# A change to a kernel

A Trainium2 kernel in raw Bass. Each change is traced through the code before it is run; then its result is given, and at the end why.

## The inputs

From the reference program:

~~~python
kernel_name = 'mk_prb_d1_jaxref_r8_c1e1c4'
~~~

The reference program's inputs, by name, type and shape:

~~~text
L0_attn_x: float32 [4, 512, 128]
L0_attn_Wq: float32 [128, 128]
L0_attn_Wk: float32 [128, 128]
L0_attn_Wv: float32 [128, 128]
L0_attn_Wo: float32 [128, 128]
L0_attn_W_down_kv: float32 [128, 32]
L0_attn_W_up_k: float32 [32, 128]
L0_attn_W_up_v: float32 [32, 128]
L0_ffn_Wr: float32 [8, 128]
L0_ffn_br: float32 [8]
L0_ffn_W1: float32 [8, 512, 128]
L0_ffn_b1: float32 [8, 512]
L0_ffn_W2: float32 [8, 128, 512]
L0_ffn_b2: float32 [8, 128]
L0_ffn_ln_w: float32 [128]
L0_ffn_ln_b: float32 [128]
~~~

## The kernel

This version passes the check below.

~~~python
import concourse.bass as bass
from concourse import mybir
from contextlib import ExitStack
fp32 = mybir.dt.float32
bf16 = mybir.dt.bfloat16
i32 = mybir.dt.int32
ALU = mybir.AluOpType
ACT = mybir.ActivationFunctionType
AX = mybir.AxisListType
P = 128
B, S, D = 4, 512, 128
HEADS, HD = 16, 8
LATENT = 32
EXPERTS, F = 8, 512
QT = S // P
TILES = B * QT
PAIRS = B * HEADS
FC = F // P
CLAMP = 10000.0
SCALE = 1.0 / (float(D) ** 0.5 + 1e-8)
SLOTS = 2
SAFE = 64.0
GROUP = 4
GROUPS = PAIRS // GROUP
UNITS = 2 * PAIRS
QUADS = UNITS // GROUP
PARTS = 3
PRODUCTS = [(0, 0), (0, 1), (1, 0), (0, 2), (2, 0), (1, 1)]
VW = HD + 1
def build(nc, x, wq, wk, wv, wo, w_down, w_up_k, w_up_v, w_router, b_router, w1, b1, w2, b2, ln_w, ln_b,
          decay, identity, fold, mend, head_ones, out):
    with ExitStack() as ctx:
        def sb(name, shape, dt=fp32):
            return ctx.enter_context(nc.sbuf_tensor(name, shape, dt))
        def sem(name):
            return ctx.enter_context(nc.semaphore(name))
        x_sb = sb("x_sb", [P, TILES, D])
        xn = x_sb
        xnT = sb("xnT", [D, TILES * P])
        wq_sb, wk_sb, wv_sb, wo_sb = (sb(n, [D, D]) for n in ("wq_sb", "wk_sb", "wv_sb", "wo_sb"))
        wq_cols = sb("wq_cols", [D, D])
        wdown_sb = sb("wdown_sb", [D, LATENT])
        wup_sb = sb("wup_sb", [LATENT, 2, D])
        wkvT_sb = sb("wkvT_sb", [D, D])
        wlatT_sb = sb("wlatT_sb", [LATENT, D])
        wrec_sb = sb("wrec_sb", [D, 2, D])
        wr_sb = sb("wr_sb", [EXPERTS, D])
        wrT_sb = sb("wrT_sb", [D, EXPERTS])
        rows_sb = sb("rows_sb", [1, EXPERTS + 2 * D])
        rows_bc = sb("rows_bc", [P, EXPERTS + 2 * D])
        ones_row = sb("ones_row", [1, P])
        b1_sb = sb("b1_sb", [EXPERTS * FC, P])
        b1T_sb = sb("b1T_sb", [P, EXPERTS * FC])
        b2_sb = sb("b2_sb", [EXPERTS, D])
        w_raw = sb("w_raw", [P, 2, EXPERTS * FC, P])
        w1_sb, w2_sb = w_raw[:, 0], w_raw[:, 1]
        probs_fast = w_raw[:].rearrange("p a b c -> p (a b c)").rearrange("p (q g n) -> p q g n", q=2, g=GROUP)
        w1T = sb("w1T", [D, EXPERTS * FC, P])
        w2T = sb("w2T", [P, EXPERTS * FC, D])
        ident = sb("ident", [P, P])
        stats = sb("stats", [P, TILES, 6])
        mv = sb("mv", [P, TILES, 2])
        std = sb("std", [P, TILES])
        rstd = sb("rstd", [P, TILES])
        newton = sb("newton", [P, 3, TILES])
        logits = sb("logits", [P, TILES, EXPERTS])
        rank = sb("rank", [P, TILES, EXPERTS])
        first = sb("first", [P, TILES, EXPERTS])
        second = sb("second", [P, TILES, EXPERTS])
        pick = sb("pick", [P, TILES, EXPERTS])
        top = sb("top", [P, 8, TILES])
        cw = sb("cw", [P, TILES, EXPERTS])
        qT_sb = sb("qT_sb", [D, TILES * P])
        kT_sb = sb("kT_sb", [D, TILES * P])
        v_sb = sb("v_sb", [P, TILES, HEADS, VW])
        attn = qT_sb[:].rearrange("p (t h d) -> p t h d", t=TILES, h=HEADS)
        fold_sb = sb("fold_sb", [P, 2, S])
        mend_sb = [sb(f"mend_sb{half}", [P, 2, (2 * half + 2) * P]) for half in range(2)]
        ones_f = sb("ones_f", [P, HEADS])
        ones_b = sb("ones_b", [P, HEADS], bf16)
        squares = sb("squares", [P, 2, S], bf16)
        square_sums = sb("square_sums", [P, 2 * B])
        finite = sb("finite", [P, 2 * B])
        all_finite = sb("all_finite", [P, 1])
        norm_max = sb("norm_max", [HEADS, B, 2])
        bound = sb("bound", [HEADS, B])
        bound_max = sb("bound_max", [HEADS, 1])
        verdict = sb("verdict", [1, 4])
        flag = sb("flag", [1, 1], i32)
        folded = sb("folded", [P, S])
        parts = sb("parts", [P, 2, PARTS, S], bf16)
        out_heads = sb("out_heads", [P, S])
        inv_fast = sb("inv_fast", [P, QT, GROUP, 1])
        stacked = sb("stacked", [P, 2, 2, HEADS, S], bf16)
        q_rows, k_rows = stacked[:, 0], stacked[:, 1]
        words = stacked[:].rearrange("p a b h s -> p (a b h s)").bitcast(fp32)
        spot = [0]
        def over(n, size, part=P):
            a = words[0:part, spot[0]:spot[0] + n * size].rearrange("p (n s) -> p n s", n=n)
            spot[0] += n * size
            return a
        decay_sb = over(QT, S)
        q_head, k_head = over(SLOTS, S, HD), over(SLOTS, S, HD)
        clipped, decayed, probs, probsT = (over(SLOTS, S) for _ in range(4))
        spot[0] = 0
        hidden = over(2 * FC, S).rearrange("p (a c) s -> p a c s", a=2)
        cwT = over(TILES, P, EXPERTS)
        x_again = over(TILES, D)
        z = over(TILES, D)
        row_max = sb("row_max", [P, SLOTS])
        neg_max = sb("neg_max", [P, SLOTS])
        row_sum = sb("row_sum", [P, SLOTS])
        inv_sum = sb("inv_sum", [P, SLOTS])
        acc = xn
        attnT = kT_sb[:].rearrange("p (t f) -> p t f", t=TILES)
        ps = ctx.enter_context(nc.psum_tensor("ps", [P, 8, 512], fp32))
        q_scr = nc.dram_tensor("q_scr", (PAIRS, HD, S), fp32, kind="Internal").ap()
        k_scr = nc.dram_tensor("k_scr", (PAIRS, HD, S), fp32, kind="Internal").ap()
        x_in = [sem(f"x_in{b}") for b in range(B)]
        small_in, w1_in, w2_in, decay_in = sem("small_in"), sem("w1_in"), sem("w2_in"), sem("decay_in")
        scratch_out, stored = sem("scratch_out"), sem("stored")
        head_in = [sem(f"head_in{u}") for u in range(SLOTS)]
        dve, gen_step = sem("dve_step"), sem("gen_step")
        ones_set, kv_sum, var_ready, std_ready, xn_ready = (
            sem(n) for n in ("ones_set", "kv_sum", "var_ready", "std_ready", "xn_ready"))
        prep_psum, prep_copied = sem("prep_psum"), sem("prep_copied")
        xnT_psum, xnT_ready = sem("xnT_psum"), sem("xnT_ready")
        wT_psum, wT_ready = sem("wT_psum"), sem("wT_ready")
        proj_psum, qk_ready, v_ready, logits_ready = (
            sem(n) for n in ("proj_psum", "qk_ready", "v_ready", "logits_ready"))
        gap_ready, gap_exp = sem("gap_ready"), sem("gap_exp")
        scores_ready, scores_read, max_ready, probs_ready = (
            sem(n) for n in ("scores_ready", "scores_read", "max_ready", "probs_ready"))
        probsT_psum, probsT_ready, attn_psum, attn_read = (
            sem(n) for n in ("probsT_psum", "probsT_ready", "attn_psum", "attn_read"))
        cw_ready, cwT_psum, cwT_ready, bias_psum, acc_ready = (
            sem(n) for n in ("cw_ready", "cwT_psum", "cwT_ready", "bias_psum", "acc_ready"))
        x_back = sem("x_back")
        const_in, zeroed, v_ones = sem("const_in"), sem("zeroed"), sem("v_ones")
        squares_ready, norms_psum, norms_read, checks_ready, checks_psum, flag_ready = (
            sem(n) for n in ("squares_ready", "norms_psum", "norms_read", "checks_ready", "checks_psum", "flag_ready"))
        parts_ready = sem("parts_ready")
        rows_in = [sem(f"rows_in{u}") for u in range(2)]
        pool_step = sem("pool_step")
        fast_scores, fast_fixed, fast_probs, fast_used, fast_out, fast_heads, fast_outT, fast_done = (
            sem(n) for n in ("fast_scores", "fast_fixed", "fast_probs", "fast_used", "fast_out", "fast_heads",
                             "fast_outT", "fast_done"))
        fast_step, after_step = sem("fast_step"), sem("after_step")
        hidden_psum, hidden_ready, y_psum, y_read = (
            sem(n) for n in ("hidden_psum", "hidden_ready", "y_psum", "y_read"))
        attnT_psum, attnT_ready, wo_psum, z_var, z_std, out_ready = (
            sem(n) for n in ("attnT_psum", "attnT_ready", "wo_psum", "z_var", "z_std", "out_ready"))
        w_groups = 2 * EXPERTS
        def head_rows(ap, b):
            return ap[:, b * S:(b + 1) * S]
        def split(eng, waiter, then, b, sides):
            waiter.wait_ge(const_in, 48)
            for side in sides:
                kept = (qT_sb, kT_sb)[side]
                buf = folded[:]
                waiter.wait_ge(qk_ready, 2 * b + side + 1)
                if b:
                    waiter.wait_ge(rows_in[(b - 1) % 2], len(PRODUCTS) * 2 * 16 * ((b - 1) // 2 + 1))
                then(eng.tensor_tensor(buf, kept[:, b * S:(b + 1) * S], fold_sb[:, side, :], ALU.mult))
                then(eng.tensor_copy(parts[:, side, 0, :], buf), parts_ready)
                then(eng.tensor_tensor(buf, buf, parts[:, side, 0, :], ALU.subtract))
                then(eng.tensor_copy(parts[:, side, 1, :], buf), parts_ready)
                then(eng.tensor_tensor(parts[:, side, 2, :], buf, parts[:, side, 1, :],
                                       ALU.subtract), parts_ready)
        block = ctx.enter_context(nc.Block())
        @block.gpsimd
        def _(pool):
            steps = [0]
            def then(ins, signal=None):
                if signal is None:
                    steps[0] += 1
                    ins.then_inc(pool_step, 1)
                    pool.wait_ge(pool_step, steps[0])
                else:
                    ins.then_inc(signal, 1)
                    done[0] += 1
                    pool.wait_ge(signal, done[0])
            done = [2 * PARTS]
            nc.gpsimd.memset(stacked[:], 0.0).then_inc(zeroed, 1)
            nc.gpsimd.memset(v_sb[:, :, :, HD:VW], 1.0).then_inc(v_ones, 1)
            pool.wait_ge(parts_ready, 2 * PARTS)
            split(nc.gpsimd, pool, then, 1, (0, 1))
            pool.wait_ge(flag_ready, 1)
            fast = pool.value_load(flag[0:1, 0:1], min_val=0, max_val=1)
            with pool.If(fast == 1):
                for b in range(2, B):
                    split(nc.gpsimd, pool, then, b, (0, 1))
        @block.sync
        def _(sp):
            for b in range(B):
                sp.dma_start(x_sb[:, b * QT:(b + 1) * QT, :],
                             x[b].rearrange("(t p) d -> p t d", p=P)).then_inc(x_in[b], 16)
            for dst, src in ((ident[:], identity), (wk_sb[:], wk), (wv_sb[:], wv), (wq_sb[:], wq),
                             (wdown_sb[:], w_down), (wup_sb[:, 0, :], w_up_k), (wup_sb[:, 1, :], w_up_v),
                             (wr_sb[:], w_router), (wo_sb[:], wo),
                             (b1_sb[:], b1.rearrange("e (c p) -> (e c) p", p=P)), (b2_sb[:], b2),
                             (rows_sb[0:1, 0:EXPERTS], b_router.rearrange("(a n) -> a n", a=1)),
                             (rows_sb[0:1, EXPERTS:EXPERTS + D], ln_w.rearrange("(a n) -> a n", a=1)),
                             (rows_sb[0:1, EXPERTS + D:], ln_b.rearrange("(a n) -> a n", a=1)), (ones_f[:], head_ones)):
                sp.dma_start(dst, src).then_inc(small_in, 16)
            sp.dma_start(fold_sb[:], fold).then_inc(const_in, 16)
            for half in range(2):
                sp.dma_start(mend_sb[half][:], mend[2 * half * P:(2 * half + 2) * P, 0:(2 * half + 2) * P]
                             .rearrange("(t p) q -> p t q", p=P)).then_inc(const_in, 16)
            sp.dma_start(w1_sb, w1.rearrange("e (c p) h -> p (e c) h", p=P)).then_inc(w1_in, 16)
            sp.dma_start(w2_sb.rearrange("p (e c) f -> p e (c f)", c=FC),
                         w2.rearrange("e h f -> h e f")).then_inc(w2_in, 16)
            sp.wait_ge(zeroed, 1)
            def stack_rows(b):
                for side in range(2):
                    for part in range(PARTS):
                        sp.wait_ge(parts_ready, (b * 2 + side) * PARTS + part + 1)
                        for n, product in enumerate(PRODUCTS):
                            if product[side] == part:
                                sp.dma_start(stacked[n * HD:(n + 1) * HD, side, b % 2, :, :],
                                             parts[:, side, part, :]).then_inc(rows_in[b % 2], 16)
            stack_rows(0)
            stack_rows(1)
            sp.wait_ge(flag_ready, 1)
            fast = sp.value_load(flag[0:1, 0:1], min_val=0, max_val=1)
            for b in range(2):
                sp.wait_ge(rows_in[b], len(PRODUCTS) * 2 * 16)
            with sp.If(fast == 1):
                for b in range(2, B):
                    sp.wait_ge(fast_scores, (b - 1) * UNITS // B)
                    stack_rows(b)
            with sp.Else():
                sp.dma_start(decay_sb, decay.rearrange("(t p) k -> p t k", p=P)).then_inc(decay_in, 16)
                for sc, src in ((q_scr, qT_sb), (k_scr, kT_sb)):
                    for b in range(B):
                        sp.dma_start(sc[b * HEADS:(b + 1) * HEADS].rearrange("h d s -> d h s"),
                                     head_rows(src, b)).then_inc(scratch_out, 16)
                sp.wait_ge(scratch_out, 2 * B * 16)
                def load_head(pair, u):
                    sp.dma_start(q_head[:, u:u + 1, :], q_scr[bass.ds(pair, 1)].rearrange("a d s -> d a s")).then_inc(head_in[u], 16)
                    sp.dma_start(k_head[:, u:u + 1, :], k_scr[bass.ds(pair, 1)].rearrange("a d s -> d a s")).then_inc(head_in[u], 16)
                for u in range(SLOTS):
                    load_head(u, u)
                with sp.Fori(0, PAIRS // SLOTS - 1) as m:
                    n = m * SLOTS
                    for u in range(SLOTS):
                        sp.wait_ge(scores_ready, (n + (u + 1)) * QT)
                        load_head(n + (SLOTS + u), u)
            sp.wait_ge(cwT_psum, 1)
            for b in range(B):
                sp.dma_start(x_again[:, b * QT:(b + 1) * QT, :], x[b].rearrange("(t p) d -> p t d", p=P)).then_inc(x_back, 16)
            for t in range(TILES):
                sp.wait_ge(out_ready, t + 1)
                sp.dma_start(out[t // QT, (t % QT) * P:(t % QT + 1) * P, :], z[:, t, :]).then_inc(stored, 16)
            sp.wait_ge(stored, TILES * 16)
        @block.tensor
        def _(pe):
            pe.wait_ge(small_in, 15 * 16)
            pe.wait_ge(ones_set, 1)
            nc.tensor.transpose(ps[:, 0, 0:EXPERTS], wr_sb[:], ident[0:EXPERTS, 0:EXPERTS])
            nc.tensor.transpose(ps[:, 0, 8:40], b1_sb[:], ident[0:32, 0:32]).then_inc(prep_psum, 1)
            nc.tensor.matmul(ps[:, 1, 0:EXPERTS + 2 * D], ones_row[:], rows_sb[:], start=True, stop=True).then_inc(prep_psum, 1)
            pe.wait_ge(kv_sum, 1)
            nc.tensor.transpose(ps[:, 2, 0:D], wk_sb[:], ident[:]).then_inc(prep_psum, 1)
            pe.wait_ge(prep_copied, 3)
            nc.tensor.matmul(ps[0:LATENT, 3, 0:D], wdown_sb[:], wkvT_sb[:], start=True, stop=True).then_inc(prep_psum, 1)
            pe.wait_ge(prep_copied, 4)
            nc.tensor.matmul(ps[:, 5, 0:2 * D], wlatT_sb[:], wup_sb[:].rearrange("l a d -> l (a d)"),
                             start=True, stop=True).then_inc(prep_psum, 1)
            pe.wait_ge(prep_copied, 5)
            for b in range(B):
                pe.wait_ge(xn_ready, (b + 1) * QT)
                for t in range(QT):
                    last = nc.tensor.transpose(ps[:, b, t * P:(t + 1) * P], xn[:, b * QT + t, :], ident[:])
                last.then_inc(xnT_psum, 1)
            def norms(b):
                pe.wait_ge(squares_ready, 2 * (b + 1))
                if b:
                    pe.wait_ge(norms_read, b)
                for side in range(2):
                    last = nc.tensor.matmul(ps[0:HEADS, side, :], ones_b[:], squares[:, side, :], start=True, stop=True)
                last.then_inc(norms_psum, 1)
            for b in range(B):
                tok = slice(b * S, (b + 1) * S)
                pe.wait_ge(xnT_ready, b + 1)
                if b:
                    pe.wait_ge(qk_ready, 2 * b)
                    pe.wait_ge(v_ready, b)
                    pe.wait_ge(logits_ready, b)
                nc.tensor.matmul(ps[:, 4, :], wq_cols[:], xnT[:, tok], start=True, stop=True)
                nc.tensor.matmul(ps[:, 5, :], wrec_sb[:, 0, :], xnT[:, tok], start=True, stop=True)
                for t in range(QT):
                    tile = xnT[:, (b * QT + t) * P:(b * QT + t + 1) * P]
                    nc.tensor.matmul(ps[:, 6, t * D:(t + 1) * D], tile, wrec_sb[:, 1, :], start=True, stop=True)
                for t in range(QT):
                    tile = xnT[:, (b * QT + t) * P:(b * QT + t + 1) * P]
                    last = nc.tensor.matmul(ps[:, 7, t * EXPERTS:(t + 1) * EXPERTS], tile, wrT_sb[:], start=True, stop=True)
                last.then_inc(proj_psum, 1)
                if b:
                    norms(b - 1)
            norms(B - 1)
            pe.wait_ge(checks_ready, 1)
            nc.tensor.transpose(ps[0:1, 2, 0:P], all_finite[:], ident[:])
            nc.tensor.transpose(ps[0:1, 2, P:P + HEADS], bound_max[:], ident[0:HEADS, 0:HEADS]).then_inc(checks_psum, 1)
            for g in range(w_groups):
                src, loaded = (w1_sb, w1_in) if g < EXPERTS else (w2_sb, w2_in)
                pe.wait_ge(loaded, 16)
                if g == 0:
                    pe.wait_ge(norms_read, B)
                    pe.wait_ge(flag_ready, 1)
                if g >= 4:
                    pe.wait_ge(wT_ready, g - 3)
                for c in range(FC):
                    last = nc.tensor.transpose(ps[:, g % 4, c * P:(c + 1) * P],
                                               src[:, (g % EXPERTS) * FC + c, :], ident[:])
                last.then_inc(wT_psum, 1)
            pe.wait_ge(wT_ready, w_groups)
            pe.wait_ge(qk_ready, 2 * B)
            pe.wait_ge(v_ready, B)
            fast = pe.value_load(flag[0:1, 0:1], min_val=0, max_val=1)
            with pe.If(fast == 1):
                def scores(n):
                    group, half, g = n // (2 * GROUP), n // GROUP % 2, n % GROUP
                    b, h = divmod(group * GROUP + g, HEADS)
                    if n % (UNITS // B) == 0:
                        pe.wait_ge(rows_in[b % 2], (b // 2 + 1) * len(PRODUCTS) * 2 * 16)
                    if n >= 2:
                        pe.wait_ge(fast_probs, n - 1)
                    for k in range(2):
                        keys = (2 * half + k) * P
                        last = nc.tensor.matmul(ps[:, 2 * (n % 2) + k, :], k_rows[:, b % 2, h, keys:keys + P],
                                                q_rows[:, b % 2, h, :], start=True, stop=True)
                    last.then_inc(fast_scores, 1)
                def outputs(quad, k):
                    group, half = divmod(quad, 2)
                    tile = 2 * half + k
                    if k == 0:
                        pe.wait_ge(fast_probs, (quad + 1) * GROUP)
                    if tile == 0 and group:
                        pe.wait_ge(fast_heads, group)
                    for g in range(GROUP):
                        b, h = divmod(group * GROUP + g, HEADS)
                        last = nc.tensor.matmul(ps[32 * g:32 * g + VW, 4, :], v_sb[:, b * QT + tile, h, :],
                                                probs_fast[:, quad % 2, g, k * S:(k + 1) * S],
                                                start=(tile == 0), stop=(tile == QT - 1))
                    if k == 1:
                        last.then_inc(fast_used, 1)
                def turn(group):
                    pe.wait_ge(fast_heads, group + 1)
                    if group:
                        pe.wait_ge(fast_done, group)
                    for t in range(QT):
                        last = nc.tensor.transpose(ps[:, 5, t * P:(t + 1) * P], out_heads[:, t * P:(t + 1) * P], ident[:])
                    last.then_inc(fast_outT, 1)
                pe.wait_ge(v_ones, 1)
                scores(0)
                scores(1)
                for n in range(2, UNITS + 4):
                    if n < UNITS:
                        scores(n)
                    quad, at = divmod(n - 1 - GROUP, GROUP)
                    if 0 <= quad < QUADS and at < 2:
                        outputs(quad, at)
                    if quad >= 1 and quad % 2 == 0 and at == 2:
                        turn(quad // 2 - 1)
                turn(GROUPS - 1)
                pe.wait_ge(fast_done, GROUPS)
            with pe.Else():
                def scores(pair, u, t):
                    s = t % SLOTS
                    nc.tensor.matmul(ps[:, s, :], q_head[:, u, t * P:(t + 1) * P], k_head[:, u, :],
                                     start=True, stop=True).then_inc(scores_ready, 1)
                def transposes(s):
                    for k in range(QT):
                        last = nc.tensor.transpose(ps[:, 2 + s, k * P:(k + 1) * P], probs[:, s, k * P:(k + 1) * P], ident[:])
                    last.then_inc(probsT_psum, 1)
                def outputs(b, h, s):
                    for k in range(QT):
                        last = nc.tensor.matmul(ps[:, 4 + s, 0:HD], probsT[:, s, k * P:(k + 1) * P],
                                                v_sb[:, bass.ds(b * QT + k, 1), bass.ds(h, 1), 0:HD], start=(k == 0), stop=(k == QT - 1))
                    last.then_inc(attn_psum, 1)
                with pe.Fori(0, B) as b, pe.Fori(0, HEADS // SLOTS) as m:
                    n = b * HEADS + m * SLOTS
                    for u in range(SLOTS):
                        pe.wait_ge(head_in[u], (n * 16 + 32))
                        for t in range(QT):
                            s = t % SLOTS
                            step = (n + u) * QT + t
                            if u or t >= SLOTS:
                                pe.wait_ge(scores_read, step - 1)
                            else:
                                pe.wait_ge(scores_read, (n + u) * QT + (t - t % SLOTS))
                            scores(n + u, u, t)
                            pe.wait_ge(probs_ready, step + 1)
                            transposes(s)
                            pe.wait_ge(probsT_ready, step + 1)
                            outputs(b, m * SLOTS + u, s)
                pe.wait_ge(attn_read, PAIRS * QT)
            pe.wait_ge(cw_ready, 1)
            for g in range(4):
                for t in range(4):
                    last = nc.tensor.transpose(ps[0:EXPERTS, g, t * P:(t + 1) * P], cw[:, g * 4 + t, :], ident[:])
            last.then_inc(cwT_psum, 1)
            pe.wait_ge(cwT_ready, 1)
            for g in range(4):
                for t in range(4):
                    last = nc.tensor.matmul(ps[:, g, t * D:(t + 1) * D], cwT[:, g * 4 + t, :], b2_sb[:], start=True, stop=True)
            last.then_inc(bias_psum, 1)
            pe.wait_ge(acc_ready, 1)
            with pe.Fori(0, B) as b:
                for e in range(EXPERTS):
                    for c in range(FC):
                        pe.wait_ge(hidden_ready, b * (EXPERTS * FC) + max(e - 1, 0) * FC + (c + 1 if e else 0))
                        nc.tensor.matmul(ps[:, c, :], w1T[:, e * FC + c, :], xnT[:, bass.ds(b * S, S)],
                                         start=True, stop=True).then_inc(hidden_psum, 1)
                    pe.wait_ge(hidden_ready, b * (EXPERTS * FC) + (e + 1) * FC)
                    pe.wait_ge(y_read, b * EXPERTS + max(e - 1, 0))
                    for c in range(FC):
                        for t in range(QT):
                            last = nc.tensor.matmul(ps[:, 4 + e % 2, t * D:(t + 1) * D],
                                                    hidden[:, e % 2, c, t * P:(t + 1) * P], w2T[:, e * FC + c, :],
                                                    start=(c == 0 and t == 0), stop=(c == FC - 1 and t == QT - 1),
                                                    skip_group_check=True)
                    last.then_inc(y_psum, 1)
            for b in range(B):
                for t in range(QT):
                    last = nc.tensor.transpose(ps[:, b, t * P:(t + 1) * P],
                                               attn[:, b * QT + t, :, :].rearrange("p h d -> p (h d)"), ident[:])
                last.then_inc(attnT_psum, 1)
            pe.wait_ge(y_read, B * EXPERTS)
            for b in range(B):
                pe.wait_ge(attnT_ready, b + 1)
                for t in range(QT):
                    last = nc.tensor.matmul(ps[:, 4 + b, t * D:(t + 1) * D], attnT[:, b * QT + t, :], wo_sb[:],
                                            start=True, stop=True)
                last.then_inc(wo_psum, 1)
        @block.scalar
        def _(act):
            act.wait_ge(var_ready, 1)
            nc.scalar.activation(std[:], newton[:, 0, :], ACT.Sqrt).then_inc(std_ready, 1)
            for b in range(B):
                act.wait_ge(xnT_psum, b + 1)
                nc.scalar.copy(xnT[:, b * S:(b + 1) * S], ps[:, b, :]).then_inc(xnT_ready, 1)
            for b in range(B):
                tok = slice(b * S, (b + 1) * S)
                act.wait_ge(proj_psum, b + 1)
                if b:
                    act.wait_ge(norms_psum, b)
                for side, (kept, scale) in enumerate(((qT_sb, SCALE), (kT_sb, 1.0))):
                    nc.scalar.activation(squares[:, side, :], ps[:, 4 + side, :], ACT.Square, scale=scale,
                                         accum_out=square_sums[:, 2 * b + side:2 * b + side + 1]).then_inc(squares_ready, 1)
                    nc.scalar.mul(kept[:, tok], ps[:, 4 + side, :], scale).then_inc(qk_ready, 1)
            for g in range(0, w_groups):
                dst = w1T if g < EXPERTS else w2T
                act.wait_ge(wT_psum, g + 1)
                nc.scalar.copy(dst[:, (g % EXPERTS) * FC:(g % EXPERTS + 1) * FC, :],
                               ps[:, g % 4, :].rearrange("p (c f) -> p c f", c=FC)).then_inc(wT_ready, 1)
            act.wait_ge(gap_ready, 1)
            nc.scalar.activation(top[:, 5, :], top[:, 4, :], ACT.Exp).then_inc(gap_exp, 1)
            act.wait_ge(flag_ready, 1)
            fast = act.value_load(flag[0:1, 0:1], min_val=0, max_val=1)
            with act.If(fast == 1):
                for n in range(UNITS):
                    quad, g = divmod(n, GROUP)
                    act.wait_ge(fast_fixed, n + 1)
                    if quad >= 2 and g == 0:
                        act.wait_ge(fast_used, quad - 1)
                    nc.scalar.activation(probs_fast[:, quad % 2, g, :].rearrange("p (k q) -> p k q", k=2),
                                         ps[:, 2 * (n % 2):2 * (n % 2) + 2, :], ACT.Exp).then_inc(fast_probs, 1)
            with act.Else():
                with act.Fori(0, PAIRS) as n:
                    for t in range(QT):
                        s = t % SLOTS
                        step = n * QT + t
                        act.wait_ge(max_ready, step + 1)
                        nc.scalar.activation(probs[:, s, :], decayed[:, s, :], ACT.Exp, bias=neg_max[:, s:s + 1],
                                             accum_out=row_sum[:, s:s + 1]).then_inc(probs_ready, 1)
                        act.wait_ge(probsT_psum, step + 1)
                        nc.scalar.copy(probsT[:, s, :], ps[:, 2 + s, :]).then_inc(probsT_ready, 1)
            with act.Fori(0, B) as b:
                for e in range(EXPERTS):
                    act.wait_ge(y_psum, b * EXPERTS + max(e - 1, 0))
                    for c in range(FC):
                        act.wait_ge(hidden_psum, b * (EXPERTS * FC) + (e * FC + c + 1))
                        nc.scalar.activation(hidden[:, e % 2, c, :], ps[:, c, :], ACT.Gelu,
                                             bias=b1T_sb[:, e * FC + c:e * FC + c + 1]).then_inc(hidden_ready, 1)
            for b in range(B):
                act.wait_ge(attnT_psum, b + 1)
                nc.scalar.copy(attnT[:, b * QT:(b + 1) * QT, :], ps[:, b, :].rearrange("p (t f) -> p t f", t=QT)).then_inc(attnT_ready, 1)
            act.wait_ge(z_var, 1)
            nc.scalar.activation(std[:], newton[:, 0, :], ACT.Sqrt).then_inc(z_std, 1)
        @block.vector
        def _(v):
            steps = [0]
            split_done = [0]
            def then(ins, signal=None):
                if signal is None:
                    steps[0] += 1
                    ins.then_inc(dve, 1)
                    v.wait_ge(dve, steps[0])
                else:
                    ins.then_inc(signal, 1)
                    split_done[0] += 1
                    v.wait_ge(signal, split_done[0])
            def refine_rstd(var, eps, waits, signal, done):
                then(nc.vector.tensor_scalar(newton[:, 0, :], var, eps, None, ALU.add))
                nc.vector.tensor_copy(newton[:, 1, :], newton[:, 0, :]).then_inc(signal, 1)
                v.wait_ge(done, 1)
                then(nc.vector.reciprocal(rstd[:], std[:]))
                then(nc.vector.tensor_tensor(newton[:, 2, :], rstd[:], rstd[:], ALU.mult))
                then(nc.vector.tensor_tensor(newton[:, 2, :], newton[:, 2, :], newton[:, 0, :], ALU.mult))
                then(nc.vector.tensor_scalar(newton[:, 2, :], newton[:, 2, :], -0.5, 1.5, ALU.mult, ALU.add))
                then(nc.vector.tensor_tensor(rstd[:], rstd[:], newton[:, 2, :], ALU.mult))
            nc.vector.memset(ones_row[:], 1.0).then_inc(ones_set, 1)
            then(nc.vector.memset(ps[:, 4, :], 0.0))
            for e in range(EXPERTS):
                last = nc.vector.memset(rank[:, :, e:e + 1], float(EXPERTS - e))
            then(last)
            for b in range(B):
                v.wait_ge(x_in[b], 16)
                for t in range(b * QT, (b + 1) * QT):
                    last = nc.vector.bn_stats(stats[:, t, :], x_sb[:, t, :])
            then(last)
            for t in range(TILES):
                last = nc.vector.bn_aggr(mv[:, t, :], stats[:, t, :])
            then(last)
            refine_rstd(mv[:, :, 1], 1e-5, None, var_ready, std_ready)
            for t in range(TILES):
                nc.vector.tensor_scalar(xn[:, t, :], x_sb[:, t, :], mv[:, t, 0:1], rstd[:, t:t + 1],
                                        ALU.subtract, ALU.mult).then_inc(xn_ready, 1)
            v.wait_ge(small_in, 15 * 16)
            nc.vector.tensor_tensor(wk_sb[:], wk_sb[:], wv_sb[:], ALU.add).then_inc(kv_sum, 1)
            then(nc.vector.tensor_copy(wq_cols[:].rearrange("p (d h) -> p d h", h=HEADS),
                                       wq_sb[:].rearrange("p (h d) -> p d h", d=HD)))
            then(nc.vector.tensor_copy(ones_b[:], ones_f[:]))
            v.wait_ge(prep_psum, 1)
            nc.vector.tensor_copy(wrT_sb[:], ps[:, 0, 0:EXPERTS])
            nc.vector.tensor_copy(b1T_sb[:], ps[:, 0, 8:40]).then_inc(prep_copied, 1)
            v.wait_ge(prep_psum, 2)
            nc.vector.tensor_copy(rows_bc[:], ps[:, 1, 0:EXPERTS + 2 * D]).then_inc(prep_copied, 1)
            v.wait_ge(prep_psum, 3)
            nc.vector.tensor_copy(wkvT_sb[:], ps[:, 2, 0:D]).then_inc(prep_copied, 1)
            v.wait_ge(prep_psum, 4)
            nc.vector.tensor_copy(wlatT_sb[:], ps[0:LATENT, 3, 0:D]).then_inc(prep_copied, 1)
            v.wait_ge(prep_psum, 5)
            then(nc.vector.tensor_copy(wrec_sb[:, 0, :].rearrange("p (d h) -> p d h", h=HEADS),
                                       ps[:, 5, 0:D].rearrange("p (h d) -> p d h", d=HD)))
            nc.vector.tensor_copy(wrec_sb[:, 1, :], ps[:, 5, D:2 * D]).then_inc(prep_copied, 1)
            def norm_maxima(b):
                v.wait_ge(norms_psum, b + 1)
                nc.vector.tensor_reduce(norm_max[:, b, :], ps[0:HEADS, 0:2, :], AX.X, ALU.max).then_inc(norms_read, 1)
            def check_range():
                v.wait_ge(squares_ready, 2 * B)
                then(nc.vector.tensor_scalar(finite[:], square_sums[:], 1e30, None, ALU.is_le))
                v.wait_ge(norms_read, B)
                then(nc.vector.tensor_reduce(all_finite[:], finite[:], AX.X, ALU.min))
                then(nc.vector.tensor_tensor(bound[:], norm_max[:, :, 0], norm_max[:, :, 1], ALU.mult))
                nc.vector.tensor_reduce(bound_max[:], bound[:], AX.X, ALU.max).then_inc(checks_ready, 1)
                v.wait_ge(checks_psum, 1)
                then(nc.vector.tensor_reduce(verdict[:, 0:1], ps[0:1, 2, 0:P], AX.X, ALU.min))
                then(nc.vector.tensor_reduce(verdict[:, 1:2], ps[0:1, 2, P:P + HEADS], AX.X, ALU.max))
                then(nc.vector.tensor_scalar(verdict[:, 2:3], verdict[:, 1:2], SAFE * SAFE, None, ALU.is_le))
                nc.vector.tensor_tensor(flag[:], verdict[:, 2:3], verdict[:, 0:1], ALU.mult).then_inc(flag_ready, 1)
            for b in range(B):
                v.wait_ge(proj_psum, b + 1)
                nc.vector.tensor_copy(v_sb[:, b * QT:(b + 1) * QT, :, 0:HD],
                                      ps[:, 6, :].rearrange("p (k h d) -> p k h d", k=QT, h=HEADS)).then_inc(v_ready, 1)
                nc.vector.tensor_tensor(logits[:, b * QT:(b + 1) * QT, :],
                                        ps[:, 7, 0:QT * EXPERTS].rearrange("p (t e) -> p t e", t=QT),
                                        rows_bc[:, None, 0:EXPERTS].to_broadcast([P, QT, EXPERTS]), ALU.add).then_inc(logits_ready, 1)
                if b:
                    norm_maxima(b - 1)
                if b == 0:
                    split(nc.vector, v, then, 0, (0, 1))
            norm_maxima(B - 1)
            check_range()
            v.wait_ge(logits_ready, B)
            def top_one(values, largest, onehot):
                ranks = top[:, 2, :]
                then(nc.vector.tensor_reduce(largest, values, AX.X, ALU.max))
                then(nc.vector.tensor_tensor(pick[:], values, largest.unsqueeze(2).to_broadcast([P, TILES, EXPERTS]), ALU.is_equal))
                then(nc.vector.tensor_tensor(pick[:], pick[:], rank[:], ALU.mult))
                then(nc.vector.tensor_reduce(ranks, pick[:], AX.X, ALU.max))
                then(nc.vector.tensor_tensor(onehot, rank[:], ranks.unsqueeze(2).to_broadcast([P, TILES, EXPERTS]), ALU.is_equal))
            top_one(logits[:], top[:, 0, :], first[:])
            then(nc.vector.scalar_tensor_tensor(logits[:], first[:], -3.0e38, logits[:], ALU.mult, ALU.add))
            top_one(logits[:], top[:, 1, :], second[:])
            nc.vector.tensor_tensor(top[:, 4, :], top[:, 1, :], top[:, 0, :], ALU.subtract).then_inc(gap_ready, 1)
            v.wait_ge(gap_exp, 1)
            then(nc.vector.tensor_scalar(top[:, 6, :], top[:, 5, :], 1.0, None, ALU.add))
            then(nc.vector.reciprocal(top[:, 6, :], top[:, 6, :]))
            then(nc.vector.tensor_tensor(top[:, 7, :], top[:, 5, :], top[:, 6, :], ALU.mult))
            then(nc.vector.tensor_tensor(first[:], first[:], top[:, 6, :].unsqueeze(2).to_broadcast([P, TILES, EXPERTS]), ALU.mult))
            then(nc.vector.tensor_tensor(second[:], second[:], top[:, 7, :].unsqueeze(2).to_broadcast([P, TILES, EXPERTS]), ALU.mult))
            nc.vector.tensor_tensor(cw[:], first[:], second[:], ALU.add).then_inc(cw_ready, 1)
            v.wait_ge(flag_ready, 1)
            fast = v.value_load(flag[0:1, 0:1], min_val=0, max_val=1)
            with v.If(fast == 1):
                v.wait_ge(const_in, 48)
                def heads(group):
                    v.wait_ge(fast_used, 2 * (group + 1))
                    if group:
                        v.wait_ge(fast_outT, group)
                    nc.vector.tensor_copy(out_heads[:], ps[:, 4, :]).then_inc(fast_heads, 1)
                def normalise(group):
                    b, h = divmod(group * GROUP, HEADS)
                    v.wait_ge(fast_outT, group + 1)
                    if group:
                        v.wait_ge(fast_done, group)
                    turned = ps[:, 5, :].rearrange("p (t g w) -> p t g w", t=QT, g=GROUP)
                    nc.vector.reciprocal(inv_fast[:], turned[:, :, :, HD:VW]).then_inc(fast_step, 1)
                    v.wait_ge(fast_step, group + 1)
                    nc.vector.tensor_tensor(attn[:, b * QT:(b + 1) * QT, h:h + GROUP, :], turned[:, :, :, 0:HD],
                                            inv_fast[:].to_broadcast([P, QT, GROUP, HD]), ALU.mult).then_inc(fast_done, 1)
                for n in range(UNITS + 2 * GROUP):
                    if n < UNITS:
                        half = n // GROUP % 2
                        wide = (2 * half + 2) * P
                        scores = ps[:, 2 * (n % 2):2 * (n % 2) + 2, 0:wide]
                        v.wait_ge(fast_scores, n + 1)
                        nc.vector.tensor_tensor(scores, scores, mend_sb[half][:],
                                                ALU.mult).then_inc(fast_fixed, 1)
                    group, at = divmod(n - 2 * GROUP, 2 * GROUP)
                    if group >= 0 and at == 3:
                        heads(group)
                    if group >= 0 and at == 6:
                        normalise(group)
            with v.Else():
                v.wait_ge(decay_in, 16)
                base = 0
                LOOP = 3
                with v.Fori(0, B) as b, v.Fori(0, HEADS) as h:
                    n = b * HEADS + h
                    for t in range(QT):
                        s = t % SLOTS
                        step = n * QT + t
                        v.wait_ge(scores_ready, step + 1)
                        nc.vector.tensor_scalar(clipped[:, s, :], ps[:, s, :], CLAMP, -CLAMP, ALU.min, ALU.max).then_inc(scores_read, 1)
                        v.wait_ge(scores_read, step + 1)
                        v.wait_ge(probs_ready, n * QT + max(t - 1, 0))
                        nc.vector.tensor_tensor(decayed[:, s, :], clipped[:, s, :], decay_sb[:, t, :], ALU.mult).then_inc(gen_step, 1)
                        v.wait_ge(gen_step, step * LOOP + (base + 1))
                        nc.vector.tensor_reduce(row_max[:, s:s + 1], decayed[:, s, :], AX.X, ALU.max).then_inc(gen_step, 1)
                        v.wait_ge(gen_step, step * LOOP + (base + 2))
                        nc.vector.tensor_scalar(neg_max[:, s:s + 1], row_max[:, s:s + 1], -1.0, None, ALU.mult).then_inc(max_ready, 1)
                        v.wait_ge(probs_ready, step + 1)
                        nc.vector.reciprocal(inv_sum[:, s:s + 1], row_sum[:, s:s + 1]).then_inc(gen_step, 1)
                        v.wait_ge(gen_step, step * LOOP + (base + 3))
                        v.wait_ge(attn_psum, step + 1)
                        nc.vector.tensor_scalar(attn[:, bass.ds(b * QT + t, 1), bass.ds(h, 1), :], ps[:, 4 + s, 0:HD].unsqueeze(1).unsqueeze(1), inv_sum[:, s:s + 1], None,
                                                ALU.mult).then_inc(attn_read, 1)
            v.wait_ge(cwT_psum, 1)
            then(nc.vector.tensor_copy(cwT.rearrange("e t p -> e (t p)"), ps[0:EXPERTS, 0:4, :].rearrange("e g p -> e (g p)")))
            nc.vector.tensor_copy(top[:, 3, :], top[:, 2, :]).then_inc(cwT_ready, 1)
            v.wait_ge(bias_psum, 1)
            nc.vector.tensor_tensor(acc[:], ps[:, 0:4, :].rearrange("p g (t d) -> p (g t) d", t=4), xn[:], ALU.add).then_inc(acc_ready, 1)
            v.wait_ge(acc_ready, 1)
            with v.Fori(0, B) as b:
                for e in range(EXPERTS):
                    v.wait_ge(y_psum, b * EXPERTS + (e + 1))
                    v.wait_ge(y_read, b * EXPERTS + e)
                    for t in range(QT):
                        tile = acc[:, bass.ds(b * QT + t, 1), :]
                        last = nc.vector.scalar_tensor_tensor(
                            tile, ps[:, 4 + e % 2, t * D:(t + 1) * D], cw[:, bass.ds(b * QT + t, 1), e], tile,
                            ALU.mult, ALU.add)
                    last.then_inc(y_read, 1)
            v.wait_ge(y_read, B * EXPERTS)
            for t in range(TILES):
                last = nc.vector.bn_stats(stats[:, t, :], acc[:, t, :])
            then(last)
            for t in range(TILES):
                last = nc.vector.bn_aggr(mv[:, t, :], stats[:, t, :])
            then(last)
            refine_rstd(mv[:, :, 1], 1e-12, None, z_var, z_std)
            for t in range(TILES):
                last = nc.vector.tensor_scalar(z[:, t, :], acc[:, t, :], mv[:, t, 0:1], rstd[:, t:t + 1],
                                               ALU.subtract, ALU.mult)
            then(last)
            wide = lambda a: rows_bc[:, None, EXPERTS + a * D:EXPERTS + (a + 1) * D].to_broadcast([P, TILES, D])
            then(nc.vector.tensor_tensor(z, z, wide(0), ALU.mult))
            then(nc.vector.tensor_tensor(z, z, wide(1), ALU.add))
            v.wait_ge(x_back, B * 16)
            then(nc.vector.tensor_tensor(z, z, x_again, ALU.add))
            v.wait_ge(wo_psum, B)
            for t in range(TILES):
                nc.vector.tensor_tensor(z[:, t, :], ps[:, 4 + t // QT, (t % QT) * D:(t % QT + 1) * D], z[:, t, :],
                                        ALU.add).then_inc(out_ready, 1)
NAMES = ["L0_attn_x", "L0_attn_Wq", "L0_attn_Wk", "L0_attn_Wv", "L0_attn_Wo", "L0_attn_W_down_kv",
         "L0_attn_W_up_k", "L0_attn_W_up_v", "L0_ffn_Wr", "L0_ffn_br", "L0_ffn_W1", "L0_ffn_b1",
         "L0_ffn_W2", "L0_ffn_b2", "L0_ffn_ln_w", "L0_ffn_ln_b"]
def kernel(**inputs):
    import numpy as np
    import concourse.bacc as bacc
    from concourse.bass_utils import run_bass_kernel_spmd
    nc = bacc.Bacc("TRN2", target_bir_lowering=False, num_devices=1)
    arrays = {name: np.ascontiguousarray(inputs[name]) for name in NAMES}
    at = np.arange(S, dtype=np.float32)
    arrays["decay"] = np.exp(np.float32(-0.01 * 0.01) * np.abs(at[:, None] - at[None, :])).astype(np.float32)
    rate = 0.01 * 0.01
    place = np.arange(S, dtype=np.float64)
    arrays["fold"] = np.ascontiguousarray(np.broadcast_to(
        np.stack([np.exp(-rate * place), np.exp(rate * place)]).astype(np.float32), (P, 2, S)))
    arrays["mend"] = np.exp(-2 * rate * np.maximum(place[:, None] - place[None, :], 0)).astype(np.float32)
    arrays["head_ones"] = np.tile(np.eye(HEADS, dtype=np.float32), (HD, 1))
    arrays["identity"] = np.eye(P, dtype=np.float32)
    arrays = {n: arrays[n] for n in NAMES + ["decay", "identity", "fold", "mend", "head_ones"]}
    aps = [nc.dram_tensor(n, a.shape, mybir.dt.from_np(a.dtype), kind="ExternalInput").ap() for n, a in arrays.items()]
    out = nc.dram_tensor("out", (B, S, D), fp32, kind="ExternalOutput").ap()
    build(nc, *aps, out)
    result = run_bass_kernel_spmd(nc, [arrays], core_ids=[0])
    return result.results[0]["out"]
~~~

## The check

Each version is built for the chip and then run in the instruction-level simulator with its race detector on. The run must end, and the outputs must be finite and agree with the reference within bounds. A version can fail by a data race, a semaphore race, a deadlock, NaN or inf, wrong values, a read of memory that it has not written, or a refusal by the build. The simulator fills memory that was never written with NaN and refuses most reads of bytes that still belong to an earlier tile.

## Change 1, to the kernel above

~~~diff
--- before.py
+++ after.py
@@ -19,7 +19,7 @@
 CLAMP = 10000.0
 SCALE = 1.0 / (float(D) ** 0.5 + 1e-8)
 SLOTS = 2
-SAFE = 64.0
+SAFE = 0.5
 GROUP = 4
 GROUPS = PAIRS // GROUP
 UNITS = 2 * PAIRS
@@ -230,6 +230,7 @@
                     sp.wait_ge(fast_scores, (b - 1) * UNITS // B)
                     stack_rows(b)
             with sp.Else():
+                sp.wait_ge(qk_ready, 2 * B)
                 sp.dma_start(decay_sb, decay.rearrange("(t p) k -> p t k", p=P)).then_inc(decay_in, 16)
                 for sc, src in ((q_scr, qT_sb), (k_scr, kT_sb)):
                     for b in range(B):
@@ -386,10 +387,6 @@
                         for t in range(QT):
                             s = t % SLOTS
                             step = (n + u) * QT + t
-                            if u or t >= SLOTS:
-                                pe.wait_ge(scores_read, step - 1)
-                            else:
-                                pe.wait_ge(scores_read, (n + u) * QT + (t - t % SLOTS))
                             scores(n + u, u, t)
                             pe.wait_ge(probs_ready, step + 1)
                             transposes(s)
@@ -410,11 +407,13 @@
             with pe.Fori(0, B) as b:
                 for e in range(EXPERTS):
                     for c in range(FC):
-                        pe.wait_ge(hidden_ready, b * (EXPERTS * FC) + max(e - 1, 0) * FC + (c + 1 if e else 0))
+                        if e:
+                            pe.wait_ge(hidden_ready, b * (EXPERTS * FC) + ((e - 1) * FC + c + 1))
                         nc.tensor.matmul(ps[:, c, :], w1T[:, e * FC + c, :], xnT[:, bass.ds(b * S, S)],
                                          start=True, stop=True).then_inc(hidden_psum, 1)
                     pe.wait_ge(hidden_ready, b * (EXPERTS * FC) + (e + 1) * FC)
-                    pe.wait_ge(y_read, b * EXPERTS + max(e - 1, 0))
+                    if e:
+                        pe.wait_ge(y_read, b * EXPERTS + e)
                     for c in range(FC):
                         for t in range(QT):
                             last = nc.tensor.matmul(ps[:, 4 + e % 2, t * D:(t + 1) * D],
@@ -479,7 +478,8 @@
                         nc.scalar.copy(probsT[:, s, :], ps[:, 2 + s, :]).then_inc(probsT_ready, 1)
             with act.Fori(0, B) as b:
                 for e in range(EXPERTS):
-                    act.wait_ge(y_psum, b * EXPERTS + max(e - 1, 0))
+                    if e >= 2:
+                        act.wait_ge(y_psum, b * EXPERTS + (e - 1))
                     for c in range(FC):
                         act.wait_ge(hidden_psum, b * (EXPERTS * FC) + (e * FC + c + 1))
                         nc.scalar.activation(hidden[:, e % 2, c, :], ps[:, c, :], ACT.Gelu,
@@ -637,7 +637,6 @@
                         v.wait_ge(scores_ready, step + 1)
                         nc.vector.tensor_scalar(clipped[:, s, :], ps[:, s, :], CLAMP, -CLAMP, ALU.min, ALU.max).then_inc(scores_read, 1)
                         v.wait_ge(scores_read, step + 1)
-                        v.wait_ge(probs_ready, n * QT + max(t - 1, 0))
                         nc.vector.tensor_tensor(decayed[:, s, :], clipped[:, s, :], decay_sb[:, t, :], ALU.mult).then_inc(gen_step, 1)
                         v.wait_ge(gen_step, step * LOOP + (base + 1))
                         nc.vector.tensor_reduce(row_max[:, s:s + 1], decayed[:, s, :], AX.X, ALU.max).then_inc(gen_step, 1)
@@ -658,7 +657,8 @@
             with v.Fori(0, B) as b:
                 for e in range(EXPERTS):
                     v.wait_ge(y_psum, b * EXPERTS + (e + 1))
-                    v.wait_ge(y_read, b * EXPERTS + e)
+                    if e:
+                        v.wait_ge(y_read, b * EXPERTS + e)
                     for t in range(QT):
                         tile = acc[:, bass.ds(b * QT + t, 1), :]
                         last = nc.vector.scalar_tensor_tensor(
~~~

### Trace

1. Hunks in order.
- `SAFE` 64.0 → 0.5: the threshold in `verdict[:, 2:3]` becomes 0.25, which steers `flag`.
- SP, Else branch: new `sp.wait_ge(qk_ready, 2 * B)` before the decay and scratch DMAs.
- PE, slow loop: both `scores_read` waits go (banks 0 and 1).
- PE, expert loop: the `hidden_ready` wait goes at e=0 and keeps its value for e>=1 (banks 0-3). The `y_read` wait goes at e=0 and rises from e-1 to e otherwise (banks 4, 5).
- ACT, expert loop: the `y_psum` wait stays only for e>=2 (`hidden`).
- DVE, slow loop: the `probs_ready` wait before `decayed` goes.
- DVE, expert loop: the `y_read` wait goes at e=0 (`acc`).

2. Which branch runs? `bound_max` is the largest product of squared head norms of q and k, and 0.25 is a small limit. The draw's scale is not printed, but `flag` = 0 is likely. All engines load the same flag after `flag_ready`, so they agree. The slow branch clips and subtracts a row maximum, so it is valid for either size of score. It must therefore be traced in full.

3. Added SP wait. `qk_ready` gets two increments per b, 8 in all, and 2*B = 8. ACT issues them before anything in this branch, so it cannot hang. Is it needed? `flag_ready` follows `squares_ready` 8, but the last `nc.scalar.mul(kept...)` into `kT_sb` comes after that square. The scratch DMA reads `kT_sb`, and the flag alone does not cover the last mul. The new wait closes that case on the newly used branch.

4. Decay and head loads land in `stacked`. Words: decay 0-2047, q_head 2048-3071, k_head 3072-4095, clipped/decayed/probs/probsT 4096-8191, out of 16384. Earlier writers are the Pool memset (`zeroed`) and the row DMAs. Each `rows_in[b]` gets 6 products x 2 sides x 16 = 192, and SP waits for 192 on both. DVE starts after `decay_in` 16, so its `clipped` writes come after those too. Scratch: 8 DMAs, wait 128, full count, before any load.

5. Head slots. Slot u gets 32 per pair. At n=0 PE waits 32; at n=2, 64; at n=62, 1024 = 32*32. A reload waits `scores_ready` of (n+u+1)*4, when the four matmuls on that slot are complete. The previous 32 was already consumed before those matmuls, so no mixed counts satisfy the wait.

6. Could PE now overwrite bank s before DVE clips it? Step 0 and step 1 use banks 0 and 1 first; the earlier users, the weight transposes, are closed by `wT_ready` 16, and the `norm_max` reads by `flag_ready`. Step 2 writes bank 0, which DVE read for step 0. Before it, at step 1, PE waited `probs_ready` 2. ACT gives that after `max_ready` 2, and DVE gives that after its own `v.wait_ge(scores_read, 2)`. So both clips have finished. In general `probs_ready` >= step implies `scores_read` >= step, stronger than the removed step-1. At pair boundaries, for instance step 4, the previous trip's `probs_ready` 4 implies `scores_read` 4, the removed value. At step 255, 255 covers 254. The removed waits were redundant.

7. Could DVE overwrite `decayed[:, s]` while ACT reads it? Step 2 writes slot 0, which ACT read at step 0. DVE at step 1 passed `v.wait_ge(probs_ready, 2)` before its reciprocal. The removed wait asked for 1. Across heads, step 4 follows `probs_ready` 4, while the old value was 4. `neg_max` and `row_sum` are held by the same wait and by `max_ready`.

8. Other rings of the slow loop. `probs` slot s: ACT at step 2 has passed `probsT_psum` 2, so the slot-0 transposes are over. `probsT` slot s: ACT waits `probsT_psum` 3, incremented by transposes issued after the outputs of step 0; the Trainium skill's TensorE page states that MATMULs complete in program order. Bank 2+s: PE has waited `probsT_ready`. Bank 4+s: outputs at step 2 follow `probs_ready` 3, hence DVE's step-2 `neg_max`, which sits several waited DVE instructions behind the step-0 attn read; the Vector queue is strict FIFO. `gen_step` runs 3 per step: 1, 2, 3, then 4, 5, 6, matching step*3+1..3.

9. `attn` aliases `qT_sb`. DVE writes it after `attn_psum`, after head loads, after `scratch_out` 128. Pool's b=1 split read it earlier and is ordered through `parts_ready` and `rows_in`. The layout of `wq_cols` is (d h), and the scratch view "h d s -> d h s" takes that same order.

10. Expert loop, PE hidden banks at e=0. b=0: banks 0-3 were read by the acc add, closed by `acc_ready`. b=1: they were last read by Gelu at b=0, e=7; PE waited `hidden_ready` 32 before the y matmuls of that expert, exactly the removed value 1*32+0. For b=3 it is 96 against 96.

11. PE y banks. b=0, e=0 writes bank 4: the slow branch ended on `attn_read` 256, the fast one on `fast_done`. e=1, bank 5: waits `y_read` 1. e=2, bank 4: waits 2, covering expert 0's read. b=1, e=0, bank 4: last read by DVE for b=0, e=6, giving `y_read` 7; PE waited 7 at e=7. b=1, e=1, bank 5: waits 9, covering count 8. Does the raised value create a cycle? Expert e needs reads of experts up to e-1, whose `y_psum` increments PE has already issued, and DVE needs nothing further from PE for them. It only costs overlap.

12. ACT `hidden`. b=1, e=0 writes slot 0, last read by the y matmuls of b=0, e=6; e=1 writes slot 1, read at e=7. ACT first waits `hidden_psum` 33, from a matmul issued after all of those. In-order MATMUL completion again orders them. For e=2, `y_psum` b*8+1 is unchanged. At b=0, the first `hidden` write over decay, q_head and k_head follows PE's `acc_ready`, thus the whole slow branch.

13. DVE `y_read` at e=0. Trip b touches acc tiles 4b..4b+3, while trip b-1 touched four others; `cw` is only read. b=0 is behind `v.wait_ge(acc_ready, 1)`. Within a trip, e=1 waits b*8+1 before rereading its tiles. The final `v.wait_ge(y_read, 32)` is intact.

14. Tail aliases after the slow branch: `x_again` lies over probs/probsT, and its DMA waits `cwT_psum`, which PE signals after `attn_read` 256. `cwT` over clipped/decayed follows DVE's last `probs_ready`. `attnT` over `kT_sb` follows the scratch reads.

15. Weighing. Every removed wait is implied by one that remains, and the one raised wait is reachable. The riskiest new access is ACT's write to `hidden` slots 0 and 1 at e=0,1 of b>=1, closed by `act.wait_ge(hidden_psum, ...)` plus TensorE order; next is the bank 0/1 rewrite, closed by `pe.wait_ge(probs_ready, step + 1)` of the preceding step. The residual doubt is the slow branch under the race detector, since it may not have run before. The forecast is a pass.

Verdict before the run: it passes the check (chance of passing: 90 in 100).

### Result

The version passed the check.

## Why change 1 passed

A near version failed with a data race:

~~~text
RaceCondition: Single-core race (core 0)
READ(kT_sb) without proper synchronization with prior op WRITE(kT_sb) which is Activation instruction #21, but this READ is only synchronized with Activation instructions through #20. The current op is SDMA packets on HWDGE queue of SP (qSPDynamicHW) engines 0,1,2,3,4,5,6,7 (#56 on engine 0).
Prior Instruction I-1951 : ACT Activation out=[dt.float32@kT_sb_set+1536:[[2048, 128], [1, 512]]] in=[dt.float32@ps_set+2560:[[4096, 128], [1, 512]], 0, 1, 0] func=ActivationFunctionType.Identity  update:S[qk_ready]++1
[cut]
~~~

From that version to this one:

~~~diff
--- before.py
+++ after.py
@@ -231,4 +231,5 @@
                     stack_rows(b)
             with sp.Else():
+                sp.wait_ge(qk_ready, 2 * B)
                 sp.dma_start(decay_sb, decay.rearrange("(t p) k -> p t k", p=P)).then_inc(decay_in, 16)
                 for sc, src in ((q_scr, qT_sb), (k_scr, kT_sb)):
~~~

The easiest place to break is SP's new route through the Else branch. The scratch DMAs there read `qT_sb` and `kT_sb`, and `flag_ready` alone does not cover the last write. ACT issues the square, then `nc.scalar.mul(kept[:, tok], ...)`. `check_range` waits `squares_ready` 2*B = 8, so the flag orders SP only behind the last square.

Counting ACT instructions gives one Sqrt, four `xnT` copies and 16 in the projection loop. The last square is #20 and the last mul is #21. The near version's message names exactly this: "only synchronized with Activation instructions through #20", with the prior write at `kT_sb_set+1536`, the b = 3 slice, updating `qk_ready`. The only differing line is `sp.wait_ge(qk_ready, 2 * B)`. The eighth `qk_ready` increment is that mul's own, so the wait closes the pair.

The deciding rule is that a wait covers an engine's instructions only up to the one whose increment it needs. It comes from the code and the message. The original kernel prints the same DMAs without the wait. Likely its `SAFE` of 64.0 kept the run out of this branch.

PE's slow-loop `scores_read` waits can go because `probs_ready` of the preceding step already implies its `scores_read`. DVE's removed `probs_ready` wait is covered by its own `v.wait_ge(probs_ready, step + 1)` of the preceding step.

On a chip. No chip run of this version is shown, and a pass in the simulator leaves that open.

The trace in hindsight. The forecast was right. Step 3 decided it: it names the last mul after the last square, and the near run confirms it.

Step 6 is false in "step 4 ... implies `scores_read` 4, the removed value": step 4 is u = 1, so the removed wait asked for 3. The remaining 4 covers it.

Step 15 is false in "Every removed wait is implied by one that remains". At b = 1, e = 0 PE's removed `y_read` wait asked for 8, while PE has waited only for 7. Bank 4 needs only 7, as step 11 found. DVE's removed `y_read` 8 is not implied either; disjoint `acc` tiles make it unneeded, as step 13 found.

Step 2's flag of 0 was a guess; the near run's race in this branch supports it. The pass settles step 15's doubt about the race detector.

To carry over. When a change steers a kernel onto a branch that may not have run, check each buffer the branch reads against its last writer's own increment; a flag derived from the instruction just before that writer does not cover it.
